# A change to a kernel

A Trainium2 kernel in raw Bass. Each change is traced through the code before it is run; then its result is given, and at the end why.

## The inputs

From the reference program:

~~~python
kernel_name = 'mk_recurrent_d1_jaxref_r8_1667d9'
~~~

The reference program's inputs, by name, type and shape:

~~~text
L0_attn_hidden_states: float32 [2, 1024, 256]
L0_attn_in_proj_w: float32 [1344, 256]
L0_attn_conv_w: float32 [768, 4]
L0_attn_conv_b: float32 [768]
L0_attn_dt_bias: float32 [64]
L0_attn_A_log: float32 [64]
L0_attn_D: float32 [64]
L0_attn_norm_w: float32 [512]
L0_attn_out_proj_w: float32 [256, 512]
L0_ffn_router_w: float32 [256, 8]
L0_ffn_gate_w: float32 [8, 256, 512]
L0_ffn_up_w: float32 [8, 256, 512]
L0_ffn_down_w: float32 [8, 512, 256]
~~~

## The kernel

This version passes the check below. Parts that the changes do not touch are left out, as marked.

~~~python
from contextlib import ExitStack
import concourse.bass as bass
import numpy as np
from concourse import mybir
FP32 = mybir.dt.float32
I32 = mybir.dt.int32
U32 = mybir.dt.uint32
ALU = mybir.AluOpType
ACT = mybir.ActivationFunctionType
AX = mybir.AxisListType
P = 128
BATCH, SEQ, DM = 2, 1024, 256
DIN, HEADS, HD, NST, KC = 512, 64, 8, 128, 4
EXPERTS, DFF = 8, 512
EPS = 1e-5
TOK = BATCH * SEQ
TILES = TOK // P
TB = SEQ // P
GT = 4
GROUPS = TILES // GT
GW = GT * P
QB = TB // GT
DK = DM // P
HB = DIN // P
XB = HB + 2
LEVELS = 7
SUF, PRE, NEXT = LEVELS - 1, LEVELS, LEVELS + 1
SLOTS = NEXT + 1
XSLOTS = SUF + 1
M_PRE, M_NEXT, M_SAME = LEVELS - 1, LEVELS, LEVELS + 1
MAPS = LEVELS + 2
KF = DFF // P
NT = TILES + EXPERTS - 1
WE = DK * DFF * 2 + KF * DM
RW = HEADS + EXPERTS
XW = DM + 2
FXN = 4
CB = 4
RING = 4
C_ID, C_SUM, C_ONE, C_TRI, C_SHIFT = 0, 1, SLOTS + 1, SLOTS + 2, SLOTS + 3
C_MASK = C_SHIFT + 1
N_CONST = C_MASK + LEVELS - 1
D_BASE = 16
V_BIAS, V_ALOG, V_D = 0, HEADS, 2 * HEADS
LOG1P_DEGREE = 9
def constant_matrices():
    k, t = np.arange(P)[:, None], np.arange(P)[None, :]
    mats = [k == t]
    for lev in range(1, LEVELS):
        same = (k >> lev) == (t >> lev)
        mats.append(same & np.where((t >> lev) & 1, k <= t, k > t))
    mats += [k > t, k <= t, k == t + 1, k >= 0 * t, k < t, t == k + 1]
    for lev in range(1, LEVELS):
        mats.append(((k >> lev) & 1 == 0) & ((t >> lev) & 1 == 1) & ((k >> lev + 1) == (t >> lev + 1)))
    return np.stack([m.astype(np.float32) for m in mats], axis=1)
def log1p_coefficients():
    cheb = np.polynomial.chebyshev.Chebyshev.interpolate(
        lambda u: np.log1p(u) / u, LOG1P_DEGREE, domain=[0, 1])
    power = cheb.convert(kind=np.polynomial.Polynomial, domain=[-1, 1], window=[-1, 1])
    return [float(c) for c in power(np.polynomial.Polynomial([0.5, 1.0])).coef]
CHUNKS = {"conv": (1, 0), "pair": (3, 0), "head": (1, 1), "norm": (0, 0), "mid": (0, 5), "turn": (3, 0),
          "tail": (1, 0)}
def steps_of(last):
    cut = [0, 5, 9, 10, HB + XB]
    steps = []
    for u in range(TB):
        if u < GT or not last:
            steps += [("conv", u // GT + 1, i) for i in range(cut[u % GT], cut[u % GT + 1])]
        ahead = u + 1 < TB or not last
        if ahead:
            steps += [("pair", u + 1, 0)] * (u % 2) + [("head", u + 1, 0)]
        steps += [("norm", u - 1, 0)] * (u > 0) + [("mid", u, 0)]
        if ahead:
            steps.append(("turn", u + 1, 0))
        steps += [("tail", u - 1, 0)] * (u > 0)
    return steps + [("norm", TB - 1, 0), ("tail", TB - 1, 0)]
def numbered(steps, a, d):
    out = []
    for step in steps:
        out.append((*step, a, d))
        a, d = a + CHUNKS[step[0]][0], d + CHUNKS[step[0]][1]
    return out, a, d
def schedule():
    body, a_batch, d_batch = numbered(steps_of(False), 0, 0)
    last, a_last, d_last = numbered(steps_of(True), 0, 0)
    places = []
    for steps in (body, last):
        where = {(kind, u): (a, d) for kind, u, i, a, d in steps}
        for kind, u, i, a, d in body:
            if kind != "conv" and (u in (TB - 1, TB - 2) or u == TB):
                where[kind, u - TB] = (a - a_batch, d - d_batch)
        places.append(where)
    first = [("pair", 0, 0, *places[0]["pair", 0]), ("head", 0, 0, *places[0]["head", 0]),
             ("turn", 0, 0, *places[0]["turn", 0])]
    blocks = HB + XB
    a0, d0 = first[0][3] - blocks, first[1][4]
    first = [("conv", 0, i, a0 + i, d0) for i in range(blocks)] + first
    return first, body, last, places, (a_batch, d_batch), (a_last, d_last), (-a0, -d0)
def mixer_moe_kernel(nc, x_in, w_main, w_dr, conv_c, head_v, norm_c, w_out, w_gate, w_up, w_down,
                     consts, out):
    START, BODY, LAST, PLACES, (A_BATCH, D_BATCH), (A_LAST, D_LAST), (A_AHEAD, D_AHEAD) = schedule()
    assert A_BATCH % RING == 0 and D_BATCH % RING == 0
    A_P1 = 4 * GROUPS
    A_OFF, D_OFF = A_P1 + A_AHEAD, D_BASE + D_AHEAD
    A_END = A_OFF + (BATCH - 1) * A_BATCH + A_LAST
    D_END = D_OFF + (BATCH - 1) * D_BATCH + D_LAST
    A_SKIP = -PLACES[0]["turn", 0][0] - CHUNKS["turn"][0]
    D_SKIP = D_AHEAD - CHUNKS["head"][1]
    COEF = log1p_coefficients()
    x_dram = x_in.rearrange("(t p) d -> p t d", p=P)
    out_dram = out.rearrange("(t p) d -> p t d", p=P)
    xs_dram = nc.dram_tensor("x_by_expert", [NT * P, XW], FP32).ap()
    g_dram = nc.dram_tensor("gate_rows", [TOK + 1, DM], FP32).ap()
    o_dram = nc.dram_tensor("mixer_rows", [TOK, DM], FP32).ap()
# ... lines 115 to 117 left out
    with ExitStack() as ctx:
        def sb(name, cols, dt=FP32):
            return ctx.enter_context(nc.sbuf_tensor(name, [P, cols], dt))
        def sem(name):
            return ctx.enter_context(nc.semaphore(name))
        CONST = sb("CONST", N_CONST * P)[:, :].rearrange("p (m t) -> p m t", m=N_CONST)
        W_MAIN = sb("W_MAIN", DK * 2 * (DIN + P))[:, :].rearrange("p (k n) -> p k n", k=DK)
        W_DR = sb("W_DR", DK * RW)[:, :].rearrange("p (k n) -> p k n", k=DK)
        CONVC = sb("CONVC", XB * 5)[:, :].rearrange("p (b j) -> p b j", j=5)
        HEADV = sb("HEADV", 3 * HEADS)
        NORMC = sb("NORMC", HB)
        W_OUT = sb("W_OUT", HB * DM)[:, :].rearrange("p (b n) -> p b n", b=HB)
        DT = sb("DT", TILES * HEADS)
        DA = sb("DA", TILES * HEADS)
        PROB = sb("PROB", TILES)
        POS = sb("POS", TILES, U32)
        EXPERT_OF = sb("EXPERT_OF", NT + 1, I32)
        VARS = sb("VARS", TILES)
        RNORM = sb("RNORM", TILES)
        MHALF = sb("MHALF", TILES)
        EA = sb("EA", HEADS)
        ZERO = sb("ZERO", XW)[:, :]
        ARENA_COLS = 41740
        ARENA = sb("ARENA", ARENA_COLS)
        EARLY = 4
        WEXP_FLAT = ARENA[:, FXN * XW:FXN * XW + EXPERTS * WE]
        WEXP = WEXP_FLAT.rearrange("p (e c) -> p e c", e=EXPERTS)
        place = [0]
        def part(cols):
            at = place[0]
            place[0] += cols
            assert place[0] <= ARENA_COLS, place[0]
            return ARENA[:, at:at + cols]
        XNT = part(DK * TOK).rearrange("p (k t) -> p k t", k=DK)
        RAW = [part(KC - 1 + GW) for _ in range(CB)]
        HIST = part(XB * (KC - 1)).rearrange("p (b j) -> p b j", b=XB)
        ACC = [part(GW) for _ in range(CB)]
        TH = [raw[:, 0:GW] for raw in RAW]
        XBC, GATE = [], []
        for _ in range(QB):
            XBC.append(part(XB * GW).rearrange("p (b t) -> p b t", b=XB))
            GATE.append(part(HB * GW).rearrange("p (b t) -> p b t", b=HB))
            if len(GATE) == 1:
                assert place[0] >= FXN * XW + EARLY * WE
        conv_end = place[0]
        XS = [part(XSLOTS * DIN).rearrange("p (l c) -> p l c", l=XSLOTS) for _ in range(2)]
        E = [part(SLOTS * P).rearrange("p (l r h) -> p l r h", l=SLOTS, r=2) for _ in range(2)]
        ETOT = [part(HEADS) for _ in range(4)]
        E2 = [part(XSLOTS * HEADS).rearrange("p (l h) -> p l h", l=XSLOTS) for _ in range(2)]
        GM = [part((LEVELS - 1) * P).rearrange("p (l t) -> p l t", l=LEVELS - 1) for _ in range(2)]
        GD = part(2)
        GJUNK = part(2 * P)
        W0 = [part(P) for _ in range(2)]
        W1 = [part(P) for _ in range(2)]
        ET = [part(MAPS * P).rearrange("p (l t) -> p l t", l=MAPS) for _ in range(2)]
        Y = [part(DIN).rearrange("p (b t) -> p b t", b=HB) for _ in range(2)]
        PR = [part(DIN if i == LEVELS % 3 else DIN // 2) for i in range(3)]
        HG = [part(DIN).rearrange("p (b t) -> p b t", b=HB) for _ in range(2)]
        SQS = [part(P) for _ in range(2)]
        SQ = [part(DIN).rearrange("p (b t) -> p b t", b=HB) for _ in range(2)]
        S = part(DIN)
        S1 = part(DIN)
        BT = [part(P) for _ in range(2)]
        XT = [part(DIN) for _ in range(2)]
        O = [part(DM) for _ in range(2)]
        place[0] = conv_end
        X = part(TILES * XW).rearrange("p (t d) -> p t d", d=XW)
        XN = X
        XNS = [part(GT * DM).rearrange("p (c d) -> p c d", c=GT) for _ in range(2)]
        XTS = [part(GT * DM).rearrange("p (c k t) -> p c k t", c=GT, k=DK) for _ in range(2)]
        STATS = part(TILES * 6).rearrange("p (t s) -> p t s", t=TILES)
        MV = part(TILES * 2).rearrange("p (t s) -> p t s", t=TILES)
        VE = part(TILES)
        RS = part(TILES)
        DTR = part(TILES * RW)
        SP_V = part(TILES * HEADS)
        SP_U = part(TILES * HEADS)
        SP_W = part(TILES * HEADS)
        SP_P = part(TILES * HEADS)
        TE = TILES * EXPERTS
        SIG, R1, R2, HOT, RANK, TOTS = (part(TE) for _ in range(6))
        CUM = [part(TE), part(TE)]
        IOTA, IOTAF = part(EXPERTS), part(EXPERTS)
        IOTAT, IOTATF = part(NT * EXPERTS), part(NT * EXPERTS)
        FIRST = part(TILES)
        CNTI, CNTS = part(EXPERTS).bitcast(I32), part(EXPERTS).bitcast(I32)
        CNTF, BASE128 = part(EXPERTS), part(EXPERTS)
        ENDS = [part(EXPERTS), part(EXPERTS)]
        LE = part(NT * EXPERTS)
        EXF = part(NT)
        POSF = part(TILES)
        IOTAK = part(TILES)
        place[0] = 0
        FX = [part(XW) for _ in range(FXN)]
        place[0] = FXN * XW + EXPERTS * WE
        FXT = [part(DM).rearrange("p (k t) -> p k t", k=DK) for _ in range(2)]
        FT = [part(DFF) for _ in range(2)]
        FG = [part(DFF) for _ in range(2)]
        FH = [part(DFF) for _ in range(2)]
        FHT = [part(DFF).rearrange("p (k t) -> p k t", k=KF) for _ in range(2)]
        TZ = [part(DM) for _ in range(2)]
        FY = [part(DM) for _ in range(2)]
        TOKENS = part(NT).bitcast(U32)
        IDX_SEEN = part(1)
        IDX = [part(1).bitcast(U32) for _ in range(2)]
        ZX = part(TILES * DM)
        ZO = part(TILES * DM)
        place[0] = 0
        ZF = part(TILES * DM)
        BA = [ctx.enter_context(nc.psum_tensor(f"BA{i}", [P, 512], FP32)) for i in range(RING)]
        BD = [ctx.enter_context(nc.psum_tensor(f"BD{i}", [P, 512], FP32)) for i in range(RING)]
        def sems(names):
            return [sem(n) for n in names.split()]
# ... lines 231 to 238 left out
        v_ready, rank_written, routed, scattered, w_out_scaled, taps_halved = sems(
            "v_ready rank_written routed scattered w_out_scaled taps_halved")
        conv_done, taps_done, tanh_done = sems("conv_done taps_done tanh_done")
        e2_ready, x_scaled, s1_ready, y0_ready = sems("e2_ready x_scaled s1_ready y0_ready")
        w0_ready, hg_ready, sq_made, sq_ready, p_chain, y_chain = sems(
# ... lines 244 to 257 left out
        block = ctx.enter_context(nc.Block())
        def ident():
            return CONST[:, C_ID, :]
        def odd(ap, lev):
            m = 1 << lev
            if len(ap.shape) == 2:
                return ap.rearrange("p (q o m) -> p q o m", o=2, m=m)[:, :, 1, :]
            return ap.rearrange("p b (q o m) -> p b q o m", o=2, m=m)[:, :, :, 1, :]
        BX, BG, BU, BH = ([BA[0], BD[0]], [BA[1], BD[1]], [BA[2], BD[2]], [BA[3], BD[3]])
        BLOCKS = HB + XB
        Z_CHUNKS = (LEVELS - 1) // 2
        OFF, NEW = Z_CHUNKS, Z_CHUNKS + 1
        def a_no(b, i):
            return b * A_BATCH + (A_OFF + i)
        def d_no(b, i):
            return b * D_BATCH + (D_OFF + i)
        def bank_of_a(i):
            return BA[(A_OFF + i) % RING]
        def bank_of_d(i):
            return BD[(D_OFF + i) % RING]
        def skipped(u, count):
            return count if u == 0 else 0
        def run_first(step):
            for s in START[:CB - 1]:
                step(0, PLACES[0], *s)
        def run(engine, step, between=lambda n: None):
            for n, s in enumerate(START[CB - 1:]):
                step(0, PLACES[0], *s)
                between(n)
            with engine.Fori(0, BATCH - 1) as b:
                for s in BODY:
                    step(b, PLACES[0], *s)
            for s in LAST:
                step(BATCH - 1, PLACES[1], *s)
        def cols_of(u):
            return slice((u % GT) * P, (u % GT + 1) * P)
        def heads_of(ap, b, u):
            return ap[:, bass.ds(b * (TB * HEADS) + u * HEADS, HEADS)]
        def load_expert(e):
            signal = expert_loaded[e]
            nc.sync.dma_start(WEXP[:, e, 0:DK * DFF].rearrange("p (k n) -> p k n", k=DK),
                            w_gate[e].rearrange("(k p) n -> p k n", p=P)).then_inc(signal, 16)
            nc.sync.dma_start(WEXP[:, e, DK * DFF:2 * DK * DFF].rearrange("p (k n) -> p k n", k=DK),
                            w_up[e].rearrange("(k p) n -> p k n", p=P)).then_inc(signal, 16)
            nc.sync.dma_start(WEXP[:, e, 2 * DK * DFF:].rearrange("p (k n) -> p k n", k=KF),
                            w_down[e].rearrange("(k p) n -> p k n", p=P)).then_inc(signal, 16)
        @block.sync
        def _(sp):
# ... lines 306 to 322 left out
            def store_mixer(b, where, u):
                sp.wait_ge(a_moved, a_no(b, where["tail", u][0]) + (RING + 1))
                sp.dma_start(o_tiles[:, bass.ds(b * TB + u, 1), :], O[u % 2].unsqueeze(1)).then_inc(o_stored[u % 2], 16)
            with sp.Fori(0, BATCH - 1) as b:
                for u in range(TB):
                    store_mixer(b, PLACES[0], u)
            for u in range(TB):
                store_mixer(BATCH - 1, PLACES[1], u)
                if u == GT:
                    sp.wait_ge(hg_ready, 2 + (BATCH - 1) * TB + GT)
                    sp.wait_ge(scattered, 16 * TILES)
                    for k in range(FXN):
# ... lines 335 to 339 left out
            for e in range(EARLY, EXPERTS):
                load_expert(e)
            def load_x(k, slot):
                sp.wait_ge(fh_ready, k - (FXN - 1))
                sp.dma_start(FX[slot].unsqueeze(1), xs_tiles[:, bass.ds(k, 1), :]).then_inc(fx_loaded[slot], 16)
            with sp.Fori(1, NT // FXN) as i:
                for slot in range(FXN):
# ... lines 347 to 359 left out
        def _(pool):
# ... lines 361 to 384 left out
            pool.wait_ge(da_ready, 1)
            def pool_step(b, where, kind, u, _, a0, d0):
                if kind == "mid":
                    par, q, tile = u % 2, u // GT, b * TB + u
# ... lines 389 to 396 left out
                    for slot in range(XSLOTS):
                        chunk = slot // 2 if slot < SUF else NEW
                        pool.wait_ge(d_moved, d_no(b, where["mid", u - 2][1] + chunk) + (RING + 1))
                        nc.gpsimd.tensor_tensor(
                            out=XS[par][:, slot, :].rearrange("p (a h) -> p a h", a=HD),
# ... lines 402 to 405 left out
                    nc.gpsimd.tensor_tensor(
                        out=Y[par], in0=XBC[q % QB][:, 0:HB, cols_of(u)],
                        in1=ET[par][:, M_SAME, :].unsqueeze(1).to_broadcast([P, HB, P]),
                        op=ALU.mult).then_inc(y0_ready, 1)
                    pool.wait_ge(d_moved, d_no(b, where["mid", u - 1][1] + NEW) + (RING + 1))
                    if u == 0:
                        zero = ZERO[:, 0:DM].unsqueeze(1).to_broadcast([P, DIN // DM, DM])
# ... lines 413 to 429 left out
            def scatter_y(k, par):
                pool.wait_ge(token_kept, k + 1)
                nc.gpsimd.tensor_tensor(out=IDX[par], in0=TOKENS[:, bass.ds(k, 1)], in1=ZERO[:, 0:1].bitcast(U32),
                                        op=ALU.add).then_inc(idx_made, 1)
                pool.wait_ge(fy_ready, k + 5)
                if not (isinstance(k, int) and k == 0):
                    pool.wait_ge(fy_stored, k * 16)
                pool.wait_ge(idx_made, k + 1)
                nc.gpsimd.tensor_tensor(out=IDX_SEEN, in0=ZERO[:, 0:1], in1=ZERO[:, 0:1], op=ALU.add)
                pool.indirect_dma_start(
                    out=g_dram, out_offset=bass.IndirectOffsetOnAxis(ap=IDX[par], axis=0),
                    in_=FY[par], in_offset=None).then_inc(fy_stored, 16)
            HALF = NT // 4 * 2
# ... lines 443 to 465 left out
        def _(act):
# ... lines 467 to 482 left out
                        nc.scalar.activation(DTR[:, bass.ds(g * (GT * RW) + 2 * h * RW, 2 * RW)],
                                             BA[2 + h][:, 0:2 * RW], ACT.Copy).then_inc(a_moved, 1)
            act.wait_ge(consts_in, 16 * 5)
            nc.scalar.activation(EA[:, :], HEADV[:, V_ALOG:V_ALOG + HEADS], ACT.Exp).then_inc(ea_ready, 1)
            act.wait_ge(a_moved, RING + A_P1)
            nc.scalar.activation(SIG.rearrange("p (t e) -> p t e", e=EXPERTS),
                                 DTR.rearrange("p (t c) -> p t c", c=RW)[:, :, HEADS:], ACT.Exp,
                                 scale=-1.0).then_inc(sig_ready, 1)
            def conv_block(b, q, i, a0):
                par, blk = (q * BLOCKS + i) % CB, i - HB
                bank = bank_of_a(a0)
                act.wait_ge(a_written, a_no(b, a0) + 1)
                act.wait_ge(conv_done, b * (QB * BLOCKS) + (q * BLOCKS + i + 1))
                if i < HB:
                    nc.scalar.activation(TH[par], bank[:, :], ACT.Tanh, scale=0.5)
                    nc.scalar.activation(ACC[par], bank[:, :], ACT.Copy).then_inc(a_moved, 1)
                    return
                before = HIST[:, blk, :] if q % QB else ZERO[:, 0:KC - 1]
                nc.scalar.activation(RAW[par][:, 0:KC - 1], before, ACT.Copy)
                nc.scalar.activation(RAW[par][:, KC - 1:], bank[:, :], ACT.Copy)
                ins = nc.scalar.activation(ACC[par], bank[:, :], ACT.Identity, scale=CONVC[:, blk, KC - 1:KC],
                                           bias=CONVC[:, blk, KC:KC + 1])
                if q % QB == 0:
                    ins = nc.scalar.activation(HIST[:, blk, :], bank[:, GW - (KC - 1):GW], ACT.Copy)
                ins.then_inc(a_moved, 1)
            def conv_tanh(b, q, i):
                act.wait_ge(taps_done, b * (QB * XB) + (q * XB + i - HB + 1))
                nc.scalar.activation(TH[(q * BLOCKS + i) % CB], ACC[(q * BLOCKS + i) % CB], ACT.Tanh).then_inc(tanh_done, 1)
            def act_step(b, where, kind, u, i, a0, d0):
                par, tile = u % 2, b * TB + u
                if kind == "conv":
                    conv_block(b, u, i, a0)
                    if i > HB:
                        conv_tanh(b, u, i - 1)
                    if i == BLOCKS - 1:
                        conv_tanh(b, u, i)
                if kind == "pair":
                    act.wait_ge(e2_ready, tile + 2)
                    for j in range(2):
                        act.wait_ge(a_written, a_no(b, a0 + j) + 1)
                        sums = bank_of_a(a0 + j)[:, :].rearrange("p (l c h) -> p l c h", c=2, h=HEADS)
                        for c in range(2):
                            ins = nc.scalar.activation(
                                E[c][:, 4 * j:4 * j + 4, :, :],
                                sums[:, :, c, :].unsqueeze(2).to_broadcast([P, 4, 2, HEADS]), ACT.Exp)
                        ins.then_inc(a_moved, 1)
                    act.wait_ge(a_written, a_no(b, a0 + 2) + 1)
                    bank = bank_of_a(a0 + 2)
                    for c in range(2):
                        nc.scalar.activation(
                            E[c][:, NEXT, :, :],
                            bank[:, c * HEADS:(c + 1) * HEADS].unsqueeze(1).to_broadcast([P, 2, HEADS]), ACT.Exp)
                        ins = nc.scalar.activation(ETOT[u % 4 + c], bank[:, (2 + c) * HEADS:(3 + c) * HEADS], ACT.Exp)
                    ins.then_inc(a_moved, 1)
                if kind == "head":
                    act.wait_ge(s1_ready, tile + 1)
                    act.wait_ge(a_written, a_no(b, a0) + 1)
                    nc.scalar.activation(XT[par], bank_of_a(a0)[:, :], ACT.Copy).then_inc(a_moved, 1)
                if kind == "turn":
                    act.wait_ge(hg_ready, tile + 1)
                    for j in range(2):
                        act.wait_ge(a_written, a_no(b, a0 + j) + 1)
                        nc.scalar.activation(ET[par][:, 4 * j:4 * j + 4, :],
                                             bank_of_a(a0 + j)[:, :].rearrange("p (l t) -> p l t", l=4),
                                             ACT.Copy).then_inc(a_moved, 1)
                    act.wait_ge(a_written, a_no(b, a0 + 2) + 1)
                    bank = bank_of_a(a0 + 2)
                    nc.scalar.activation(BT[par], bank[:, 0:P], ACT.Copy)
                    nc.scalar.activation(ET[par][:, M_SAME, :], bank[:, P:2 * P], ACT.Copy).then_inc(
                        a_moved, 1 + skipped(u, A_SKIP))
                if kind == "norm":
                    act.wait_ge(hg_ready, tile + 3)
                    act.wait_ge(sq_ready, tile + 1)
                    nc.scalar.activation(SQ[par], HG[par], ACT.Square).then_inc(sq_made, 1)
                if kind == "tail":
                    act.wait_ge(a_written, a_no(b, a0) + 1)
                    act.wait_ge(o_stored[par], b * (8 * TB) + (16 * (u // 2) + 16))
                    nc.scalar.activation(VARS[:, bass.ds(tile, 1)], bank_of_a(a0)[:, DM:DM + 1], ACT.Copy)
                    nc.scalar.activation(O[par], bank_of_a(a0)[:, 0:DM], ACT.Copy).then_inc(a_moved, 1)
            act.wait_ge(taps_halved, 1)
            act.wait_ge(zero_made, 1)
# ... lines 564 to 567 left out
            nc.scalar.activation(SP_U, SP_U, ACT.Exp, scale=-1.0).then_inc(u_ready, 1)
            for blk in range(HB):
                ins = nc.scalar.activation(W_OUT[:, blk, :], W_OUT[:, blk, :], ACT.Copy, scale=NORMC[:, blk:blk + 1])
            ins.then_inc(w_out_scaled, 1)
            run(act, act_step)
            def gate(k, par):
                act.wait_ge(fg_full, k + 1)
                nc.scalar.activation(FT[par], BG[par][:, :], ACT.Tanh, scale=0.5)
                nc.scalar.activation(FG[par], BG[par][:, :], ACT.Copy).then_inc(ft_ready, 1)
            def turned(k, par):
                act.wait_ge(fxt_full, k + 1)
                nc.scalar.activation(FXT[par], BX[par][:, 0:DM].rearrange("p (k t) -> p k t", k=DK),
                                     ACT.Copy).then_inc(fxt_ready, 1)
            def hidden(k, par):
                act.wait_ge(fht_full, k + 1)
                nc.scalar.activation(FHT[par], BH[par][:, :].rearrange("p (k t) -> p k t", k=KF),
                                     ACT.Copy).then_inc(fht_ready, 1)
            def output(k, par):
                act.wait_ge(fy_full, k + 1)
                nc.scalar.activation(TZ[par], BX[par][:, DM:2 * DM], ACT.Tanh, scale=0.5).then_inc(tz_ready, 1)
            turned(0, 0)
            gate(0, 0)
# ... lines 590 to 607 left out
        def _(pe):
# ... lines 609 to 627 left out
            def pe_step(b, where, kind, u, i, a0, d0):
                par, tile, q = u % 2, b * TB + u, u // GT
                def bank_a(j):
                    pe.wait_ge(a_moved, a_no(b, a0 + j) + 1)
                    return bank_of_a(a0 + j)
                def bank_d(j):
                    pe.wait_ge(d_moved, d_no(b, d0 + j) + 1)
                    return bank_of_d(d0 + j)
                if kind == "conv":
                    bank = bank_a(0)
                    for k in range(DK):
# ... lines 639 to 641 left out
                    ins.then_inc(a_written, 1)
                if kind == "pair":
                    if u == 0:
                        pe.wait_ge(da_ready, 1)
                    da = DA[:, bass.ds(b * (TB * HEADS) + u * HEADS, 2 * HEADS)]
                    for j in range(2):
                        bank = bank_a(j)
                        for slot in range(4 * j, 4 * j + 4):
                            ins = nc.tensor.matmul(bank[:, (slot % 4) * 2 * HEADS:(slot % 4 + 1) * 2 * HEADS],
                                                   lhsT=CONST[:, C_SUM + slot, :], rhs=da, start=True, stop=True)
                        ins.then_inc(a_written, 1)
                    bank = bank_a(2)
                    for j, m in enumerate((C_SUM + NEXT, C_ONE)):
                        ins = nc.tensor.matmul(bank[:, j * 2 * HEADS:(j + 1) * 2 * HEADS], lhsT=CONST[:, m, :],
                                               rhs=da, start=True, stop=True)
                    ins.then_inc(a_written, 1)
                if kind == "head":
                    pe.wait_ge(conv_done, b * (QB * BLOCKS) + (CB + (q + 1) * BLOCKS))
                    bank = bank_d(0)
                    nc.tensor.matmul(bank[:, 0:P], lhsT=XBC[q % QB][:, HB, cols_of(u)],
                                     rhs=XBC[q % QB][:, HB + 1, cols_of(u)], start=True,
                                     stop=True).then_inc(d_written, 1 + skipped(u, D_SKIP))
                    bank = bank_a(0)
                    for blk in range(HB):
                        ins = nc.tensor.transpose(bank[:, blk * P:(blk + 1) * P], XBC[q % QB][:, blk, cols_of(u)], ident())
                    ins.then_inc(a_written, 1)
                if kind == "turn":
                    pe.wait_ge(a_moved, a_no(b, where["pair", u - par][0] + 2) + (RING + 1))
                    by_token = [E[par][:, slot, :, :].rearrange("p r h -> p (r h)")
                                for slot in [*range(LEVELS - 1), PRE]] + [W1[par]]
                    for j in range(2):
                        bank = bank_a(j)
# ... lines 674 to 678 left out
                    bank = bank_a(2)
                    nc.tensor.transpose(bank[:, 0:P], XBC[q % QB][:, HB, cols_of(u)], ident())
                    nc.tensor.transpose(bank[:, P:2 * P], W0[par], ident()).then_inc(
                        a_written, 1 + skipped(u, A_SKIP))
                if kind == "mid":
                    for lev in range(1, LEVELS):
                        if lev % 2 == 1:
                            bank = bank_d(lev // 2)
                        pe.wait_ge(x_scaled, tile * XSLOTS + lev)
                        for blk in range(HB):
                            at = ((lev - 1) % 2) * HB * 64 + blk * 64
                            ins = nc.tensor.matmul(bank[:, at:at + 64], lhsT=XS[par][:, lev - 1, blk * P:(blk + 1) * P],
                                                   rhs=odd(GM[par][:, lev - 1, :], lev), start=True, stop=True)
                        if lev % 2 == 0:
                            ins.then_inc(d_written, 1)
                    bank = bank_d(OFF)
                    state = S1 if u == 0 else S
                    if u == 0:
                        pe.wait_ge(s1_ready, tile + 3)
                    else:
                        pe.wait_ge(d_moved, d_no(b, where["mid", u - 1][1] + NEW) + (RING + 1))
                    for blk in range(HB):
                        ins = nc.tensor.matmul(bank[:, blk * P:(blk + 1) * P], lhsT=state[:, blk * P:(blk + 1) * P],
                                               rhs=XBC[q % QB][:, HB + 1, cols_of(u)], start=True, stop=True)
                    ins.then_inc(d_written, 1)
                    bank = bank_d(NEW)
                    pe.wait_ge(x_scaled, (tile + 1) * XSLOTS)
                    pe.wait_ge(a_moved, a_no(b, where["turn", u][0] + 2) + (RING + 1))
                    nc.tensor.matmul(bank[:, :], lhsT=BT[par], rhs=XS[par][:, SUF, :], start=True,
                                     stop=True).then_inc(d_written, 1)
                if kind == "tail":
                    bank = bank_a(0)
                    if u == 0:
                        pe.wait_ge(w_out_scaled, 1)
                    pe.wait_ge(hg_ready, tile + 3)
                    for blk in range(HB):
                        nc.tensor.matmul(bank[:, 0:DM], lhsT=HG[par][:, blk, :], rhs=W_OUT[:, blk, :],
                                         start=(blk == 0), stop=(blk == HB - 1))
                    pe.wait_ge(sq_ready, tile + 3)
                    nc.tensor.matmul(bank[:, DM:DM + 1], lhsT=SQS[par], rhs=CONST[:, C_ONE, 0:1], start=True,
# ... lines 719 to 728 left out
            pe.wait_ge(d_moved, RING + D_END)
            def turn(k, par, slot, loads):
                pe.wait_ge(fx_loaded[slot], loads)
                pe.wait_ge(fy_ready, k + 1)
                for j in range(DK):
                    ins = nc.tensor.transpose(BX[par][:, j * P:(j + 1) * P], FX[slot][:, j * P:(j + 1) * P], ident())
                ins.then_inc(fxt_full, 1)
            def gate_up(k, par):
                e = pe.value_load(EXPERT_OF[0:1, bass.ds(k, 1)], min_val=0, max_val=EXPERTS - 1)
                pe.wait_ge(experts_in, e + 1)
                pe.wait_ge(fxt_ready, k + 1)
                for at, bank, full in ((0, BG[par], fg_full), (DK * DFF, BU[par], fu_full)):
                    for j in range(DK):
                        ins = nc.tensor.matmul(bank[:, :], lhsT=FXT[par][:, j, :],
                                               rhs=WEXP_FLAT[:, bass.ds(e * WE + (at + j * DFF), DFF)],
                                               start=(j == 0), stop=(j == DK - 1))
                    ins.then_inc(full, 1)
            def hidden(k, par):
                pe.wait_ge(fh_ready, k + 1)
                for j in range(KF):
                    ins = nc.tensor.transpose(BH[par][:, j * P:(j + 1) * P], FH[par][:, j * P:(j + 1) * P], ident())
                ins.then_inc(fht_full, 1)
            def down(k, par):
                e = pe.value_load(EXPERT_OF[0:1, bass.ds(k, 1)], min_val=0, max_val=EXPERTS - 1)
                pe.wait_ge(fht_ready, k + 1)
                for j in range(KF):
                    ins = nc.tensor.matmul(BX[par][:, DM:2 * DM], lhsT=FHT[par][:, j, :],
                                           rhs=WEXP_FLAT[:, bass.ds(e * WE + (2 * DK * DFF + j * DM), DM)],
                                           start=(j == 0), stop=(j == KF - 1))
                ins.then_inc(fy_full, 1)
# ... lines 759 to 779 left out
        def _(dve):
            chain = [0]
            def link(ins):
                chain[0] += 1
                ins.then_inc(dve_chain, 1)
                dve.wait_ge(dve_chain, chain[0])
            def tt(out, a, b, op):
                return nc.vector.tensor_tensor(out=out, in0=a, in1=b, op=op)
# ... lines 788 to 816 left out
            def by_expert(ap):
                return ap.rearrange("p (t e) -> p t e", e=EXPERTS)
            def over_tiles(ap):
                return ap.unsqueeze(1).to_broadcast([P, TILES, EXPERTS])
            def over_experts(ap):
                return ap.unsqueeze(2).to_broadcast([P, TILES, EXPERTS])
# ... lines 823 to 839 left out
            V = SP_V.rearrange("p (t h) -> p t h", h=HEADS)
# ... lines 841 to 875 left out
            def then(ins):
                chain[0] += 1
                ins.then_inc(dve_chain, 1)
            def softplus(n):
                for k in (2 * n, 2 * n + 1):
# ... lines 881 to 896 left out
                    elif k == LOG1P_DEGREE + 2:
                        then(nc.vector.scalar_tensor_tensor(out=DT[:, :], in0=SP_V, scalar=0.0, in1=SP_P,
                                                            op0=ALU.max, op1=ALU.add))
                    else:
                        dve.wait_ge(ea_ready, 1)
                        nc.vector.scalar_tensor_tensor(
                            out=DA[:, :].rearrange("p (t h) -> p t h", h=HEADS),
                            in0=DT[:, :].rearrange("p (t h) -> p t h", h=HEADS), scalar=-1.0,
                            in1=EA[:, :].unsqueeze(1).to_broadcast([P, TILES, HEADS]), op0=ALU.mult,
                            op1=ALU.mult).then_inc(da_ready, 1)
            def taps(b, q, i, a0):
                par, blk = (q * BLOCKS + i) % CB, i - HB
                dve.wait_ge(a_moved, a_no(b, a0) + (RING + 1))
                for j in range(KC - 2, -1, -1):
                    ins = nc.vector.scalar_tensor_tensor(out=ACC[par], in0=RAW[par][:, j:j + GW],
                                                         scalar=CONVC[:, blk, j:j + 1], in1=ACC[par],
                                                         op0=ALU.mult, op1=ALU.add)
                    if j > 0:
                        ins.then_inc(conv_chain, 1)
                        dve.wait_ge(conv_chain, b * (QB * XB * 2) + ((q * XB + blk) * 2 + (KC - 1 - j)))
                ins.then_inc(taps_done, 1)
            def conv_silu(b, q, i):
                dve.wait_ge(tanh_done, b * (QB * XB) + (q * XB + i - HB + 1))
                nc.vector.scalar_tensor_tensor(out=XBC[q % QB][:, i - HB, :], in0=TH[(q * BLOCKS + i) % CB],
                                               scalar=1.0, in1=ACC[(q * BLOCKS + i) % CB],
                                               op0=ALU.add, op1=ALU.mult).then_inc(conv_done, 1)
            def dve_step(b, where, kind, u, i, a0, d0):
                par, tile, q = u % 2, b * TB + u, u // GT
                if kind == "conv" and i == 0 and u > 0:
                    dve.wait_ge(hg_ready, b * TB + ((u - 1) * GT + 2))
                if kind == "conv" and i < HB:
                    slot = (u * BLOCKS + i) % CB
                    dve.wait_ge(a_moved, a_no(b, a0) + (RING + 1))
                    nc.vector.scalar_tensor_tensor(out=GATE[u % QB][:, i, :], in0=TH[slot], scalar=1.0,
                                                   in1=ACC[slot], op0=ALU.add, op1=ALU.mult).then_inc(conv_done, 1)
                if kind == "conv" and i >= HB:
                    taps(b, u, i, a0)
                    if i > HB:
                        conv_silu(b, u, i - 1)
                    if i == BLOCKS - 1:
                        conv_silu(b, u, i)
                if kind == "head":
                    dve.wait_ge(d_written, d_no(b, d0) - (D_BASE - 1))
                    bank = bank_of_d(d0)
                    for j, m in enumerate((C_ID, C_SHIFT)):
                        nc.vector.tensor_tensor_reduce(
# ... lines 943 to 956 left out
                if kind == "mid":
                    dve.wait_ge(a_moved, a_no(b, where["turn", u][0] + 1) + (RING + 1))
                    def taken(j):
                        return d_no(b, d0 + j) + (RING + 1)
                    def products(lev):
                        return PR[lev % 3][:, 0:HB * 64]
                    def scale(lev):
                        if lev == 0:
                            pairs = XBC[q % QB][:, 0:HB, cols_of(u)].rearrange("p b (q o) -> p b q o", o=2)[:, :, :, 0]
                            decay = ET[par][:, M_NEXT, :].rearrange("p (q o) -> p q o", o=2)[:, :, 0]
                            tt(products(0).rearrange("p (b q) -> p b q", b=HB), pairs,
                               decay.unsqueeze(1).to_broadcast([P, HB, 64]), ALU.mult).then_inc(p_chain, 1)
                            return
                        if lev % 2 == 1:
                            dve.wait_ge(d_written, d_no(b, d0 + lev // 2) - (D_BASE - 1))
                        m = 1 << lev
                        shape = [P, HB, 64 // m, m]
                        at = ((lev - 1) % 2) * HB * 64
                        z = bank_of_d(d0 + (lev - 1) // 2)[:, at:at + HB * 64].rearrange(
                            "p (b q m) -> p b q m", b=HB, m=m)
                        ins = tt(products(lev).rearrange("p (b q m) -> p b q m", b=HB, m=m), z,
                                 odd(ET[par][:, lev - 1, :], lev).unsqueeze(1).to_broadcast(shape), ALU.mult)
                        ins.then_inc(d_moved if lev % 2 == 0 else p_chain, 1)
                    def add(lev):
                        if lev % 2 == 0 and lev > 0:
                            dve.wait_ge(d_moved, taken((lev - 1) // 2))
                        else:
                            dve.wait_ge(p_chain, tile * P_TILE + ((lev + 1) // 2 + 1))
                        if lev == 0:
                            dve.wait_ge(y0_ready, tile + 1)
                        else:
                            dve.wait_ge(y_chain, tile * Y_TILE + lev)
                        m = 1 << lev
# ... lines 990 to 992 left out
                    P_TILE, Y_TILE = (LEVELS + 1) // 2, LEVELS + 1
                    scale(0)
                    for lev in range(1, LEVELS):
                        scale(lev)
                        add(lev - 1)
                    dve.wait_ge(d_written, d_no(b, d0 + OFF) - (D_BASE - 1))
                    tt(PR[LEVELS % 3].rearrange("p (b t) -> p b t", b=HB),
                       bank_of_d(d0 + OFF)[:, :].rearrange("p (b t) -> p b t", b=HB),
                       ET[par][:, M_PRE, :].unsqueeze(1).to_broadcast([P, HB, P]), ALU.mult).then_inc(d_moved, 1)
                    add(LEVELS - 1)
                    dve.wait_ge(d_moved, taken(OFF))
                    dve.wait_ge(y_chain, tile * Y_TILE + LEVELS)
                    tt(Y[par], Y[par], PR[LEVELS % 3].rearrange("p (b t) -> p b t", b=HB), ALU.add).then_inc(y_chain, 1)
                    dve.wait_ge(d_written, d_no(b, d0 + NEW) - (D_BASE - 1))
                    dve.wait_ge(s1_ready, tile + 3)
                    tt(S, bank_of_d(d0 + NEW)[:, :], S1, ALU.add).then_inc(d_moved, 1)
                    dve.wait_ge(y_chain, (tile + 1) * Y_TILE)
                    dve.wait_ge(a_moved, a_no(b, where["tail", u - 2][0]) + (RING + 1))
                    tt(HG[par], Y[par], GATE[q % QB][:, :, cols_of(u)], ALU.mult).then_inc(hg_ready, 1)
                if kind == "norm":
                    dve.wait_ge(sq_made, tile + 1)
                    dve.wait_ge(a_moved, a_no(b, where["tail", u - 2][0]) + (RING + 1))
                    nc.vector.tensor_reduce(SQS[par], SQ[par].rearrange("p b t -> p t b"), AX.X,
                                            ALU.add).then_inc(sq_ready, 1)
            run_first(dve_step)
            run(dve, dve_step, softplus)
            dve.wait_ge(a_moved, RING + A_END)
            nc.vector.tensor_scalar(RNORM[:, :], VARS[:, :], 16 * 0.25 / DIN, 16 * EPS, ALU.mult, ALU.add).then_inc(rn_var, 1)
            dve.sem_inc(fy_ready, 4)
            def expert_half(k, par, slot):
                dve.wait_ge(ft_ready, k + 1)
                nc.vector.scalar_tensor_tensor(out=FG[par], in0=FT[par], scalar=1.0, in1=FG[par],
                                               op0=ALU.add, op1=ALU.mult).then_inc(fa_ready, 1)
                nc.vector.tensor_copy(TOKENS[:, bass.ds(k, 1)], FX[slot][:, DM:DM + 1]).then_inc(token_kept, 1)
                dve.wait_ge(fu_full, k + 1)
                dve.wait_ge(fa_ready, k + 1)
                nc.vector.scalar_tensor_tensor(out=FH[par], in0=BU[par][:, :], scalar=FX[slot][:, DM + 1:XW], in1=FG[par],
                                               op0=ALU.mult, op1=ALU.mult).then_inc(fh_ready, 1)
            def expert_output(k, par):
                dve.wait_ge(tz_ready, k + 1)
                if not isinstance(k, int) or k >= 2:
                    dve.wait_ge(fy_stored, (k - 1) * 16)
                nc.vector.scalar_tensor_tensor(out=FY[par], in0=TZ[par], scalar=1.0, in1=BX[par][:, DM:2 * DM],
                                               op0=ALU.add, op1=ALU.mult).then_inc(fy_ready, 1)
# ... lines 1037 to 1056 left out
def kernel(**inputs):
    import concourse.bacc as bacc
    from concourse.bass_utils import run_bass_kernel_spmd
    def get(name):
        return np.ascontiguousarray(inputs[name])
    def by_p(a):
        return a.reshape(HEADS, HD, *a.shape[1:]).swapaxes(0, 1).reshape(a.shape)
    w_in = get("L0_attn_in_proj_w")
    gate, x, bc, dt = w_in[:DIN], w_in[DIN:2 * DIN], w_in[2 * DIN:2 * DIN + 2 * NST], w_in[2 * DIN + 2 * NST:]
    conv = np.concatenate([get("L0_attn_conv_w"), get("L0_attn_conv_b")[:, None]], axis=1)
    conv = np.concatenate([by_p(conv[:DIN]), conv[DIN:]])
    arrays = {
        "x": get("L0_attn_hidden_states").reshape(TOK, DM),
        "w_main": np.concatenate([by_p(gate), by_p(x), bc]).T,
        "w_dr": np.concatenate([dt.T, get("L0_ffn_router_w")], axis=1),
        "conv_c": conv.reshape(XB, P, KC + 1).transpose(1, 0, 2).reshape(P, XB * (KC + 1)),
        "head_v": np.concatenate([get("L0_attn_dt_bias"), get("L0_attn_A_log"), get("L0_attn_D")])[None],
        "norm_c": by_p(get("L0_attn_norm_w")).reshape(HB, P).T,
# ... lines 1075 to 1082 left out
    args = [nc.dram_tensor(f"in_{n}", a.shape, FP32, kind="ExternalInput").ap() for n, a in arrays.items()]
    out = nc.dram_tensor("out_0_dram", [TOK, DM], FP32, kind="ExternalOutput").ap()
# ... lines 1085 to 1088 left out
~~~

## The check

Each version is built for the chip and then run in the instruction-level simulator with its race detector on. The run must end, and the outputs must be finite and agree with the reference within bounds. A version can fail by a data race, a semaphore race, a deadlock, NaN or inf, wrong values, a read of memory that it has not written, or a refusal by the build. The simulator fills memory that was never written with NaN and refuses most reads of bytes that still belong to an earlier tile.

## Change 1, to the kernel above

~~~diff
--- before.py
+++ after.py
@@ -58,18 +58,22 @@
         lambda u: np.log1p(u) / u, LOG1P_DEGREE, domain=[0, 1])
     power = cheb.convert(kind=np.polynomial.Polynomial, domain=[-1, 1], window=[-1, 1])
     return [float(c) for c in power(np.polynomial.Polynomial([0.5, 1.0])).coef]
+BLOCKS = HB + XB
+CUT = [0, 3, 4, 6]
 CHUNKS = {"conv": (1, 0), "pair": (3, 0), "head": (1, 1), "norm": (0, 0), "mid": (0, 5), "turn": (3, 0),
           "tail": (1, 0)}
 def steps_of(last):
-    cut = [0, 5, 9, 10, HB + XB]
+    cut = CUT + [BLOCKS]
+    order = [*range(HB, BLOCKS), *range(HB)]
     steps = []
     for u in range(TB):
+        conv = []
         if u < GT or not last:
-            steps += [("conv", u // GT + 1, i) for i in range(cut[u % GT], cut[u % GT + 1])]
+            conv = [("conv", u // GT + 1, i) for i in order[cut[u % GT]:cut[u % GT + 1]]]
         ahead = u + 1 < TB or not last
         if ahead:
             steps += [("pair", u + 1, 0)] * (u % 2) + [("head", u + 1, 0)]
-        steps += [("norm", u - 1, 0)] * (u > 0) + [("mid", u, 0)]
+        steps += conv + [("norm", u - 1, 0)] * (u > 0) + [("mid", u, 0)]
         if ahead:
             steps.append(("turn", u + 1, 0))
         steps += [("tail", u - 1, 0)] * (u > 0)
@@ -92,9 +96,8 @@
         places.append(where)
     first = [("pair", 0, 0, *places[0]["pair", 0]), ("head", 0, 0, *places[0]["head", 0]),
              ("turn", 0, 0, *places[0]["turn", 0])]
-    blocks = HB + XB
-    a0, d0 = first[0][3] - blocks, first[1][4]
-    first = [("conv", 0, i, a0 + i, d0) for i in range(blocks)] + first
+    a0, d0 = first[0][3] - BLOCKS, first[1][4]
+    first = [("conv", 0, i, a0 + i, d0) for i in range(BLOCKS)] + first
     return first, body, last, places, (a_batch, d_batch), (a_last, d_last), (-a0, -d0)
 def mixer_moe_kernel(nc, x_in, w_main, w_dr, conv_c, head_v, norm_c, w_out, w_gate, w_up, w_down,
                      consts, out):
@@ -264,7 +267,6 @@
                 return ap.rearrange("p (q o m) -> p q o m", o=2, m=m)[:, :, 1, :]
             return ap.rearrange("p b (q o m) -> p b q o m", o=2, m=m)[:, :, :, 1, :]
         BX, BG, BU, BH = ([BA[0], BD[0]], [BA[1], BD[1]], [BA[2], BD[2]], [BA[3], BD[3]])
-        BLOCKS = HB + XB
         Z_CHUNKS = (LEVELS - 1) // 2
         OFF, NEW = Z_CHUNKS, Z_CHUNKS + 1
         def a_no(b, i):
@@ -275,6 +277,8 @@
             return BA[(A_OFF + i) % RING]
         def bank_of_d(i):
             return BD[(D_OFF + i) % RING]
+        def place_of(q, i):
+            return q * BLOCKS + (i if q == 0 else (i - HB) % BLOCKS)
         def skipped(u, count):
             return count if u == 0 else 0
         def run_first(step):
@@ -489,10 +493,10 @@
                                  DTR.rearrange("p (t c) -> p t c", c=RW)[:, :, HEADS:], ACT.Exp,
                                  scale=-1.0).then_inc(sig_ready, 1)
             def conv_block(b, q, i, a0):
-                par, blk = (q * BLOCKS + i) % CB, i - HB
+                par, blk = place_of(q, i) % CB, i - HB
                 bank = bank_of_a(a0)
                 act.wait_ge(a_written, a_no(b, a0) + 1)
-                act.wait_ge(conv_done, b * (QB * BLOCKS) + (q * BLOCKS + i + 1))
+                act.wait_ge(conv_done, b * (QB * BLOCKS) + (place_of(q, i) + 1))
                 if i < HB:
                     nc.scalar.activation(TH[par], bank[:, :], ACT.Tanh, scale=0.5)
                     nc.scalar.activation(ACC[par], bank[:, :], ACT.Copy).then_inc(a_moved, 1)
@@ -507,7 +511,7 @@
                 ins.then_inc(a_moved, 1)
             def conv_tanh(b, q, i):
                 act.wait_ge(taps_done, b * (QB * XB) + (q * XB + i - HB + 1))
-                nc.scalar.activation(TH[(q * BLOCKS + i) % CB], ACC[(q * BLOCKS + i) % CB], ACT.Tanh).then_inc(tanh_done, 1)
+                nc.scalar.activation(TH[place_of(q, i) % CB], ACC[place_of(q, i) % CB], ACT.Tanh).then_inc(tanh_done, 1)
             def act_step(b, where, kind, u, i, a0, d0):
                 par, tile = u % 2, b * TB + u
                 if kind == "conv":
@@ -656,7 +660,7 @@
                                                rhs=da, start=True, stop=True)
                     ins.then_inc(a_written, 1)
                 if kind == "head":
-                    pe.wait_ge(conv_done, b * (QB * BLOCKS) + (CB + (q + 1) * BLOCKS))
+                    pe.wait_ge(conv_done, b * (QB * BLOCKS) + (CB + q * BLOCKS + (BLOCKS if u == 0 else XB)))
                     bank = bank_d(0)
                     nc.tensor.matmul(bank[:, 0:P], lhsT=XBC[q % QB][:, HB, cols_of(u)],
                                      rhs=XBC[q % QB][:, HB + 1, cols_of(u)], start=True,
@@ -905,7 +909,7 @@
                             in1=EA[:, :].unsqueeze(1).to_broadcast([P, TILES, HEADS]), op0=ALU.mult,
                             op1=ALU.mult).then_inc(da_ready, 1)
             def taps(b, q, i, a0):
-                par, blk = (q * BLOCKS + i) % CB, i - HB
+                par, blk = place_of(q, i) % CB, i - HB
                 dve.wait_ge(a_moved, a_no(b, a0) + (RING + 1))
                 for j in range(KC - 2, -1, -1):
                     ins = nc.vector.scalar_tensor_tensor(out=ACC[par], in0=RAW[par][:, j:j + GW],
@@ -917,15 +921,15 @@
                 ins.then_inc(taps_done, 1)
             def conv_silu(b, q, i):
                 dve.wait_ge(tanh_done, b * (QB * XB) + (q * XB + i - HB + 1))
-                nc.vector.scalar_tensor_tensor(out=XBC[q % QB][:, i - HB, :], in0=TH[(q * BLOCKS + i) % CB],
-                                               scalar=1.0, in1=ACC[(q * BLOCKS + i) % CB],
+                nc.vector.scalar_tensor_tensor(out=XBC[q % QB][:, i - HB, :], in0=TH[place_of(q, i) % CB],
+                                               scalar=1.0, in1=ACC[place_of(q, i) % CB],
                                                op0=ALU.add, op1=ALU.mult).then_inc(conv_done, 1)
             def dve_step(b, where, kind, u, i, a0, d0):
                 par, tile, q = u % 2, b * TB + u, u // GT
-                if kind == "conv" and i == 0 and u > 0:
+                if kind == "conv" and i == HB and u > 0:
                     dve.wait_ge(hg_ready, b * TB + ((u - 1) * GT + 2))
                 if kind == "conv" and i < HB:
-                    slot = (u * BLOCKS + i) % CB
+                    slot = place_of(u, i) % CB
                     dve.wait_ge(a_moved, a_no(b, a0) + (RING + 1))
                     nc.vector.scalar_tensor_tensor(out=GATE[u % QB][:, i, :], in0=TH[slot], scalar=1.0,
                                                    in1=ACC[slot], op0=ALU.add, op1=ALU.mult).then_inc(conv_done, 1)
@@ -1007,6 +1011,7 @@
                     dve.wait_ge(s1_ready, tile + 3)
                     tt(S, bank_of_d(d0 + NEW)[:, :], S1, ALU.add).then_inc(d_moved, 1)
                     dve.wait_ge(y_chain, (tile + 1) * Y_TILE)
+                    dve.wait_ge(conv_done, b * (QB * BLOCKS) + (CB + (q + 1) * BLOCKS))
                     dve.wait_ge(a_moved, a_no(b, where["tail", u - 2][0]) + (RING + 1))
                     tt(HG[par], Y[par], GATE[q % QB][:, :, cols_of(u)], ALU.mult).then_inc(hg_ready, 1)
                 if kind == "norm":
~~~

### Trace

1. Hunks in order.
- `BLOCKS` and `CUT = [0, 3, 4, 6]` become module names; `steps_of` uses `cut = [0, 3, 4, 6, 10]`, takes convs in the order 4..9, 0..3, and places them after `pair`/`head` instead of before. This moves A numbers (banks BA, semaphores `a_written`, `a_moved`).
- `schedule`: START renamed to `BLOCKS`, same arithmetic.
- Local `BLOCKS` removed; `place_of(q, i)` added.
- `conv_block`, `conv_tanh`, `taps`, `conv_silu`, gate branch: slot of RAW/TH/ACC, and the wait on `conv_done`, by `place_of`.
- PE `head`: smaller `conv_done` wait for u > 0.
- DVE: the `hg_ready` wait moves to i == HB; a new `conv_done` wait stands before HG.

2. `place_of`. For q=0 it is i. For q=1, i=4 gives 10, i=9 gives 15, i=0 gives 16, i=3 gives 19. For q=2, 20..29. These match issue order. q=0 appears only in START, whose order is 0..9, because BODY uses `u // GT + 1`. Slots modulo 4 therefore rotate. `conv_block` waits for `place + 1` on a count that starts at CB (inferred from the `CB +` in the `head` wait), so place minus 4 is finished. Silu lags by one block but completes block 9 before the gates, so `conv_done` rises in place order. No slot clash there.

3. Does HIST still order its read after its write? Group 1 block i waits `conv_done` ≥ 10 + (i-4) + 1 = i + 7, which is i + 3 blocks done; block i of group 0 needs i + 1. Its `conv_done` follows `tanh_done`, `taps_done` and `a_moved` of the same block. The chain holds.

4. Is the PE `head` wait enough? Head 4 (q=1) waits b·20 + 4 + 10 + 6, that is places 10..15, blocks 4..9: every XBC block. Heads 1..3 wait only CB + XB, but for b=0 head 0 has waited 14 in the same PE stream. Head 8 waits 4 + 20 + 6, again all XBC blocks. Those convs stand at u=4..6, before the head issued at step 7. GATE is read by HG, and the new wait CB + (q+1)·10 covers it; for q=1 at u=4 the gates were issued at step 3 on the same engine. Closed by `dve.wait_ge(conv_done, ...)`.

5. Totals per body: convs 20, pairs 4·3 = 12, heads 8, turns 24, tails 8: 72 A numbers, and 8 + 40 = 48 D numbers. Both divide by RING, so the asserts pass.

6. START takes its places from the end of the body. Step u=7 in the new order: pair 8 (3), head 8 (1), conv blocks 0..3 (4, since `cut[3:5]` is 6..10), norm, mid, turn 8 (3), tail 6 (1). This is 12 numbers, 60..71. Minus 72:
- pair at -12..-10
- head at -9
- gate convs at -8..-5
- turn at -4..-2
- tail at -1

START is `a0 = -12 - 10 = -22`, convs at -22..-13, then pair -12, head -9, turn -4. Question: who uses -8..-5 in START? The ten convs of group 0 have all been put before the pair, so nothing does. Before the change the convs came ahead of the pair and the body ended pair -8, head -5, turn -4, tail -1: no gap between head and turn.

7. Is the gap compensated? `A_SKIP = -PLACES[0]["turn", 0][0] - 3` = 4 - 3 = 1, which accounts only for the tail and is added after the last transfer of turn 0. The head's `a_moved` and `a_written` increments are plain 1; only its D increment carries `skipped(u, D_SKIP)`. D side: head at -6, D_AHEAD = 6, D_SKIP = 5, covering the five mid chunks: consistent.

8. Numbers. A_P1 = 16, A_AHEAD = 22, A_OFF = 38. Phase 1 ends with `a_moved` = RING + 16 = 20, as `act.wait_ge(a_moved, RING + A_P1)` states. START convs have a_no 16..25, pair 26..28, head 29, turn 34..36.
- Before conv 0 PE needs `a_moved` ≥ 17 and it is 20: fine.
- After ten convs ACT brings it to 30, after the pair's three to 33, after the head to 34.
- PE turn 0: `pe.wait_ge(a_moved, a_no(b, where["pair", 0][0] + 2) + (RING + 1))` = 28 + 5 = 33: passes.
- PE turn 0 `bank_a(0)`: `pe.wait_ge(a_moved, a_no(b, a0 + j) + 1)` = 35. The value can reach only 34.

9. Could another increment give the missing one? Every printed `a_moved` increment is an ACT evacuation. The next, in ACT's turn 0, waits `a_written` ≥ 34 + 1 = 35, and `a_written` stands at 16 + 10 + 3 + 1 = 30. It comes from PE, which is stuck. DVE stops at mid 0, whose `a_moved` wait is a_no(turn)+1 plus 5 = 35 + 5 = 40. The left-out lines of `pe_step` are not touched by the diff, and the old counts closed without a gap, so they supply no extra four. Bank parity hides nothing: the gap of 4 keeps the banks aligned, but the counts are short by 4.

10. Anything earlier? START's convs use the same slots, banks and waits as before, relative to their own numbers. `run_first` handles three convs on DVE, the rest in `run`; the order 0..9 is unchanged. The moved `hg_ready` wait needs u > 0 and is not reached. No new operand form reaches an engine, and storage is unchanged, so neither a build refusal nor a race shows before the stop.

11. Weighing: the slot and data dependencies of the reordered convs hold, but START skips four A numbers between head and turn, and no increment stands for them. PE waits for `a_moved` ≥ 35 at 34, ACT waits for PE, DVE and Pool wait for both. This is met on every schedule, before any body step. The forecast is a deadlock at turn 0.

Verdict before the run: it deadlocks (chance of passing: 3 in 100).

### Result

The version deadlocked.

~~~text
DeadlockException: Deadlock detected!
simulate(): machine quiescent with 22 timeline(s) still parked — deadlock:
  core 0 I-1091: parked on SemWait { wait: SyncWait { sync_type: semaphore, id: 100, ant_name: Some("a_written"), wait_mode: sem_ge_imm, wait_value: Some(35), wait_reg: None }, receive_overhead_ns: 8 }
  core 0 I-1848: parked on SemWait { wait: SyncWait { sync_type: semaphore, id: 101, ant_name: Some("a_moved"), wait_mode: sem_ge_imm, wait_value: Some(35), wait_reg: None }, receive_overhead_ns: 29 }
  core 0 I-319: parked on SemWait { wait: SyncWait { sync_type: semaphore, id: 101, ant_name: Some("a_moved"), wait_mode: sem_ge_imm, wait_value: Some(41), wait_reg: None }, receive_overhead_ns: 8 }
[cut]
~~~

## Trying a fix

Steps 6 to 9 found this: PE parks on `a_moved` at 35 and ACT on `a_written` at 35 in `turn` 0. The third wait, `a_moved` at 41, is likely Pool's; the rest is cut. Adding the four missing counts at `head` 0 keeps the new order.

~~~diff
--- before.py
+++ after.py
@@ -109,4 +109,5 @@
     D_END = D_OFF + (BATCH - 1) * D_BATCH + D_LAST
     A_SKIP = -PLACES[0]["turn", 0][0] - CHUNKS["turn"][0]
+    A_GAP = PLACES[0]["turn", 0][0] - PLACES[0]["head", 0][0] - CHUNKS["head"][0]
     D_SKIP = D_AHEAD - CHUNKS["head"][1]
     COEF = log1p_coefficients()
@@ -542,5 +543,6 @@
                     act.wait_ge(s1_ready, tile + 1)
                     act.wait_ge(a_written, a_no(b, a0) + 1)
-                    nc.scalar.activation(XT[par], bank_of_a(a0)[:, :], ACT.Copy).then_inc(a_moved, 1)
+                    nc.scalar.activation(XT[par], bank_of_a(a0)[:, :], ACT.Copy).then_inc(
+                        a_moved, 1 + skipped(u, A_GAP))
                 if kind == "turn":
                     act.wait_ge(hg_ready, tile + 1)
@@ -669,5 +671,5 @@
                     for blk in range(HB):
                         ins = nc.tensor.transpose(bank[:, blk * P:(blk + 1) * P], XBC[q % QB][:, blk, cols_of(u)], ident())
-                    ins.then_inc(a_written, 1)
+                    ins.then_inc(a_written, 1 + skipped(u, A_GAP))
                 if kind == "turn":
                     pe.wait_ge(a_moved, a_no(b, where["pair", u - par][0] + 2) + (RING + 1))
~~~

The body ends with both tails, so head 0 stands at -10 and turn 0 at -5: the gap is 4. After head 0 `a_written` is 34 and `a_moved` 38, so the waits for 35 pass only after the evacuation. `A_SKIP` is 2, and `a_moved` ends at 43, which is 4 + 39. Heads in the body have u > 0 and stay at 1. The remaining risk is an ordering in the left-out lines that the moved convs disturbed. Chance of passing: 82 in 100.

The patched version passed the check.

The run confirms that four counts at `head` 0 carry both semaphores past turn 0, and no second fault shows; no chip ran it. This cures the fault and keeps the new order. It gives up one small overlap at the start: turn 0's first bank was last used by the pair, yet PE now waits until head 0 is evacuated. That the wait for 41 is Pool's remains a guess at left-out lines.

## Why change 1 failed

The rule is the code's own: a number that no transfer owns must be paid for by an increment before the first wait beyond it, or be taken off in the wait, as the `d_written` waits take off `D_BASE - 1`. `A_SKIP` pays only for the two tails, and only after turn 0. Before the change step u=7 had no convs, so head and turn were adjacent. The code settles that a chip would hang too (not run): PE and ACT each wait for a count that only the other can raise.

The trace in hindsight. The forecast was right. Steps 6 to 8 decided it. Some of their numbers are false, because step 6 leaves out tail 7, which `steps_of` appends after the loop. The end of the body is 13 numbers (59..71), each place step 6 gives for pair, head, convs and turn is one too high, the gap is -9..-6, and START begins at -23. The places it gives for the old order are off in the same way: pair -9, head -6, turn -5, tails -2 and -1. In step 7 `A_SKIP` is 2, for two tails, and in step 8 A_AHEAD is 23 and A_OFF 39. The two shifts cancel, so the transfer numbers 16 to 36 and the waits of step 8 stand. Step 1 is false in "START renamed to `BLOCKS`": the diff puts the module name `BLOCKS` in the place of the local `blocks`, and `START` keeps its name. Step 9 is false in "DVE stops at mid 0": the body's first step is head 1, where DVE waits `d_written` ≥ 22 - 15 = 7, and head 0 has brought it to 1 + 5 = 6 only, with PE stuck in turn 0. So DVE does not reach the wait for 40. Step 2's start of `conv_done` at CB is inferred, and step 9's view of the unseen `pe_step` lines is an assumption that the failing run bears out. The patched version passes, which agrees with the trace's finding that the slot and data dependencies of the reordered convs hold.

To carry over. When steps are reordered in a schedule whose prologue borrows places from the end of the loop body, check that the borrowed steps stay adjacent once the unborrowed ones are removed, or that a skip increment pays for each gap before the first wait beyond it.
